# A change to a kernel

A Trainium2 kernel in raw Bass. Each change is traced through the code before it is run; then its result is given, and at the end why.

## The inputs

The reference program's inputs, by name, type and shape:

~~~text
x: float32 [8, 256, 128]
itok_B_0_2: int32 [8]
fside_Bx8_0: float32 [8, 8]
condB_sharedgateprob: float32 [8]
L0_cond_W1: float32 [128, 32]
L0_cond_b1: float32 [32]
L0_cond_v: float32 [32]
L0_ffn_ln1_g: float32 [128]
L0_ffn_ln1_b: float32 [128]
L0_ffn_w1: float32 [512, 128]
L0_ffn_b1: float32 [512]
L0_ffn_ln2_g: float32 [512]
L0_ffn_ln2_b: float32 [512]
L0_ffn_w2: float32 [128, 512]
L0_ffn_b2: float32 [128]
L1_cond_Wg: float32 [8, 128, 512]
L1_cond_Wu: float32 [8, 128, 512]
L1_cond_Wd: float32 [8, 512, 128]
L1_cond_Sg: float32 [128, 512]
L1_cond_Su: float32 [128, 512]
L1_cond_Sd: float32 [512, 128]
L1_ffn_w_gate: int32 [384, 128]
L1_ffn_w_up: int32 [384, 128]
L1_ffn_w_down: int32 [128, 384]
~~~

## The kernel

This version passes the check below. Parts that the changes do not touch are left out, as marked.

~~~python
from contextlib import ExitStack
import concourse.bass as bass
from concourse import mybir
F32 = mybir.dt.float32
F32R = mybir.dt.float32r
BF16 = mybir.dt.bfloat16
I32 = mybir.dt.int32
ALU = mybir.AluOpType
ACT = mybir.ActivationFunctionType
AX_X = mybir.AxisListType.X
P = 128
NEG = -1e30
LO = 32
LN_EPS = 1e-5
CLIP_EPS = 1e-5
QMAX = 127.0
ROUND = 12582912.0
STEP = 1.0 / 127.0
XB_SLOT = 32
Q1_SLOT = (14, 15)
EXP_SLOT = 8
GELU_SLOT = 22
TURN_BACK_SLOT = 22
ADD_SLOT = 23
CENTRE_SLOT = (23, 24, 26, 28)
NORM_SLOT = (24, 26, 28, 30)
MAX_SLOT = (25, 27, 29, 30)
ROUND_SLOT = (26, 28, 30, 31)
TURN_SLOT = (28, 31, 32, 34)
TAKE_SLOT = (29, 31, 32, 34)
FFN0_SLOT = (31, 32, 34, 35)
END = 39
FIRST_CENTRE = (23, 23, 23, 25)
FIRST_NORM = (24, 26, 28, 29)
FIRST_MAX = (25, 27, 28, 30)
FIRST_ROUND = (26, 28, 30, 31)
FIRST_TURN = (26, 28, 30, 31)
FIRST_TAKE = (27, 29, 32, 33)
# ... lines 39 to 41 left out
FIRST_SLOTS = (*((n,) for n in range(33)), (33, 34), (35, 36), (37, 38))
FFN_AT = (5, 7, 8)
LOW_DVE = (0, 2, 3, 6, 14, 15, 21, 25, 30, 35)
LAG = 5
LAST_LAG = 3
END_LAG = 2
IDLE_END = 2
RING = 6
EXPERTS_BEFORE = 4
HIGH_PRE = {3: (0, 1, 2), 4: (3, 4, 5), 9: (6,), 17: (7, 8), 22: (9, 10), 24: (11,)}
LOW_PE = {3: (0,), 9: (1, 2, 3, 4), 20: (5, 6, 7, 8), 24: (9, 10, 11)}
LOW_TAKE = {7: (0,), 9: (1,), 10: (2, 3), 17: (4,), 22: (5, 6), 24: (7, 8), 25: (9, 10), 26: (11,)}
IDLE_FIRST = 5
IDLE_AFTER = {0: 1, 2: 2, 7: 1, 8: 3}
IDLE_IN_BANK_OF = {26: (2, 9), 27: (2, 9), 28: (2, 9), 29: (1, 9), 38: (1, 10)}
SPLIT_FIRST = {3: (4, 0), 4: (4, 1), 7: (4, 2), 9: (5, 0), 12: (5, 1), 13: (5, 2), 15: (6, 0), 16: (6, 1), 17: (6, 2),
               18: (7, 0), 19: (7, 1), 20: (7, 2), 23: (8, 0), 26: (8, 1), 28: (8, 2)}
def at_least(eng, sem, value):
    if isinstance(value, int) and value <= 0:
        return
    eng.wait_ge(sem, value)
def build(nc, x, itok, fside, sgate, c_w1, c_b1, c_v, ln1_g, ln1_b, w1, b1, ln2_g, ln2_b, w2, b2,
          Wg, Wu, Wd, Sg, Su, Sd, w_gate, w_up, w_down, out):
    B, S, D = x.shape
    A = c_w1.shape[1]
    H = w1.shape[0]
    E, _, F = Wg.shape
    H1 = w_gate.shape[0]
    NX = E + 1
    NB = 2
    TT = NB * S
    NBLK = TT // P
    LB = S // P
    NT = B * S // TT
    FC = F // P
    HC = H // P
    GC = H1 // P
    NE = NX * FC
    WC = 3 * F
    assert D == P and TT == 512 and F == 512 and H == 512
    EXPERTS = [("expert", c) for c in range(NE)]
    MIDDLE = list(EXPERTS)
    for c, at in enumerate(FFN_AT):
        MIDDLE.insert(at, ("ffn", c))
    FFN = [("ffn", c) for c in range(GC)]
    SEQ = [EXPERTS] + [MIDDLE] * (NT - 2) + [EXPERTS + FFN] + [FFN]
    BASE = [sum(len(q) for q in SEQ[:t]) for t in range(NT + 2)]
    CHUNKS = BASE[NT + 1]
    TILE_OF = [t for t in range(NT + 1) for _ in SEQ[t]]
    def group(g):
        t = TILE_OF[g]
        kind, c = SEQ[t][g - BASE[t]]
        return (t, c // FC) if kind == "expert" else (t - 1, "ffn")
    FIRST_OF, LAST_OF = {}, {}
# ... lines 96 to 98 left out
    BANK = {k: 1 if k == (NT - 2, "ffn") else 0 if k[1] == "ffn" else k[1] % 2 for k in FIRST_OF}
    TAKEN = {k: n + 1 for n, k in enumerate(sorted((q for q in LAST_OF if q[1] != "ffn"), key=LAST_OF.get))}
    def last_user(k):
        earlier = [q for q in FIRST_OF if BANK[q] == BANK[k] and FIRST_OF[q] < FIRST_OF[k]]
        return max(earlier, key=FIRST_OF.get) if earlier else None
    DUE = []
# ... lines 105 to 114 left out
    def by_dve(g):
        t = TILE_OF[g]
        pos = g - BASE[t]
        if t == NT or t == NT - 1 and pos >= NE:
            return True
        return pos in (low_dve_first if t == 0 else LOW_DVE)
# ... lines 121 to 124 left out
    with ExitStack() as ctx:
        def sb(name, shape, dt=F32):
            return ctx.enter_context(nc.sbuf_tensor(name, shape, dt))
        def psum(name, shape, dt=F32):
            return ctx.enter_context(nc.psum_tensor(name, shape, dt))
        def sem(name):
            return ctx.enter_context(nc.semaphore(name))
        gate_ps = psum("gate_ps", [P, 2, TT])
        up_ps = psum("up_ps", [P, 2, TT])
        down_ps = psum("down_ps", [P, 2, TT])
        bank_a = psum("bank_a", [P, 512])
        bank_b = psum("bank_b", [P, 512])
        wx_hi = sb("wx_hi", [P, NX, WC], F32R)
        wx_lo = sb("wx_lo", [P, NX, WC], F32R)
        wf = sb("wf", [P, 3, H1], F32R)
        stage = sb("stage", [P, 2, WC])
        w1q = sb("w1q", [P, H], BF16)
        w2q = sb("w2q", [P, HC, D], BF16)
        cw1 = sb("cw1", [P, A])
        cw1_wide = sb("cw1_wide", [P, NBLK * (P + A)])
        cb1_all = sb("cb1_all", [P, 1])
        v_all = sb("v_all", [P, NB, LB])
        g1_bc = sb("g1_bc", [P, D])
        be1_bc = sb("be1_bc", [P, D])
        b1_bc = sb("b1_bc", [P, H])
        g2_bc = sb("g2_bc", [P, H])
        be2_bc = sb("be2_bc", [P, H])
        b2_bc = sb("b2_bc", [P, D])
        itok_bc = sb("itok_bc", [P, B], I32)
        fs_bc = sb("fs_bc", [P, B, E])
        sg_bc = sb("sg_bc", [P, B])
        zero = sb("zero", [P, 1], BF16)
        ident = sb("ident", [P, P])
        ident_bf = sb("ident_bf", [P, P], BF16)
        mask = sb("mask", [P, 3, LB, S], BF16)
# ... lines 160 to 198 left out
        tanhT = hid[:, 1, 0:P]
# ... lines 200 to 221 left out
        h_lo = sb("h_lo", [P, RING, TT], F32R)
        acc = sb("acc", [P, TT])
        neg_f32 = acc[0:LO + NB, 0:NB * P].rearrange("p (b q) -> p b q", b=NB)
        fT = sb("fT", [P, TT])
        y_hi = sb("y_hi", [P, TT], F32R)
        y_lo = sb("y_lo", [P, TT], F32R)
        small_in = sem("small_in")
        cw_in = sem("cw_in")
        wide_ok = sem("wide_ok")
        kinds_in = sem("kinds_in")
        ln1_in = sem("ln1_in")
        w12_in = sem("w12_in")
        wf_in = sem("wf_in")
        first_in = sem("first_in")
        raw_in = [[sem(f"raw_in{n}_{part}") for part in range(3)] for n in range(2)]
        const_ok = sem("const_ok")
        scal_ok = sem("scal_ok")
        wsum_ok = sem("wsum_ok")
        wmean_ok = sem("wmean_ok")
# ... lines 241 to 255 left out
        tanh_ok = sem("tanh_ok")
# ... lines 257 to 326 left out
        def low_done(g):
            mine = sum(by_dve(n) == by_dve(g) for n in range(g + 1))
            return (lo_dve_ok if by_dve(g) else lo_pool_ok), mine
        def slots_at(t, pos):
            return FIRST_SLOTS[pos] if t == 0 else (pos,)
        def low_bank(n):
            return (gate_ps[:, 0, :], gate_ps[:, 1, :], up_ps[:, 0, :])[n % 3]
        def ffn_out():
            return fT[:, :]
        ffn1_ps = (up_ps[:, 1, 0:H1], down_ps[:, 0, 0:H1], down_ps[:, 1, 0:H1])
        def ffn0_bank(t, j):
            return (bank_a, bank_a, gate_ps[:, 1, :], down_ps[:, 0, :])[j] if t == 0 else bank_a
        def turn_bank(t, j):
            return down_ps[:, 1, :] if t == 0 and j % 2 else bank_b[:, :]
        def x1T_bank(t, j=0):
            return up_ps[:, 0 if j == NBLK - 1 else 1, :] if t == 0 else bank_b[:, :]
        def half_cols(h):
            return slice(h * S, (h + 1) * S)
# ... lines 345 to 347 left out
        def last_rows(i):
            return slice((NT - 1) * NBLK + i * LB, (NT - 1) * NBLK + (i + 1) * LB)
        def last_turn_bank(i):
            return (bank_a[:, 0:S], gate_ps[:, (CHUNKS - 2) % 2, 0:S])[i]
        block = ctx.enter_context(nc.Block())
        def expert_dma(eng, e, part):
            st = stage[:, e % 2, part * F:(part + 1) * F]
            src = ((Wg, Wu, Wd)[part][e] if e < E else (Sg, Su, Sd)[part])
            if part == 2:
                st, src = st.rearrange("p (c d) -> p c d", c=FC), src.rearrange("(c p) d -> p c d", p=P)
            eng.dma_start(st, src).then_inc(raw_in[e % 2][part], 16)
        def expert_split(eng, e, parts=3):
            eng.wait_ge(whi_ok, 3 * e + parts)
            eng.wait_ge(wlo_ok, 3 * e + parts)
        @block.sync
        def _(sp):
            def store_rows(rows, done):
                sp.wait_ge(out_ok, done)
                sp.dma_start(out_tiles[:, rows, :], x1_all[:, rows, :]).then_inc(stored, 16)
            def store_tile(t):
                store_rows(slice(t * NBLK, (t + 1) * NBLK), t + 1)
            def load_tile(t):
                sp.wait_ge(x1_ok, NBLK * t)
                sp.wait_ge(bar_ok, t)
                sp.dma_start(xin[:, :, 0:D], x_tiles[:, t * NBLK:(t + 1) * NBLK, :]).then_inc(x_in, 16)
                sp.dma_start(itok_r[:, :], itok[t * NB:(t + 1) * NB].rearrange("(b o) -> b o", o=1))\
                    .then_inc(itok_in, 16)
            for h, arrived in enumerate((x_first_in, x_in)):
                sp.dma_start(xin[:, h * LB:(h + 1) * LB, 0:D], x_tiles[:, h * LB:(h + 1) * LB, :]).then_inc(arrived, 16)
            sp.dma_start(itok_bc[:, :], itok.partition_broadcast(P)).then_inc(kinds_in, 16)
            sp.dma_start(itok_r[:, :], itok[0:NB].rearrange("(b o) -> b o", o=1)).then_inc(itok_in, 16)
            sp.dma_start(w12[:, 0, :].rearrange("p (c d) -> p c d", c=HC),
                         w1.rearrange("(c p) d -> p c d", p=P)).then_inc(w12_in, 16)
            sp.dma_start(w12[:, 1, :], w2).then_inc(w12_in, 16)
            for e in range(2):
                for part in range(3):
                    expert_dma(sp, e, part)
            for n, wsrc in enumerate((w_gate, w_up)):
                sp.dma_start(wf_raw[:, n, :].bitcast(I32).rearrange("p (c d) -> p c d", c=GC),
                             wsrc.rearrange("(c p) d -> p c d", p=P)).then_inc(wf_in, 16)
            sp.dma_start(wf_raw[:, 2, :].bitcast(I32), w_down).then_inc(wf_in, 16)
            for dst, src in ((g1_bc, ln1_g), (be1_bc, ln1_b)):
                sp.dma_start(dst[:, :], src.partition_broadcast(P)).then_inc(ln1_in, 16)
            for dst, src in ((b1_bc, b1), (b2_bc, b2)):
                sp.dma_start(dst[:, :], src.partition_broadcast(P)).then_inc(small_in, 16)
            sp.dma_start(fs_bc[:, :, :], fside.partition_broadcast(P)).then_inc(small_in, 16)
            sp.dma_start(sg_bc[:, :], sgate.partition_broadcast(P)).then_inc(small_in, 16)
            for dst, src in ((g2_bc, ln2_g), (be2_bc, ln2_b)):
                sp.dma_start(dst[:, :], src.partition_broadcast(P)).then_inc(small_in, 16)
            for e in range(2, NX):
                for part in range(3):
                    expert_split(sp, e - 2, part + 1)
                    expert_dma(sp, e, part)
                if e == EXPERTS_BEFORE + 1:
                    load_tile(1)
            for t in range(1, NT - 1):
                load_tile(t + 1)
                store_tile(t - 1)
            store_tile(NT - 2)
            for i in range(2):
                store_rows(last_rows(i), NT + i)
            sp.wait_ge(stored, 16 * (NT + 1))
        def raw_count(e):
            return 16 * (e // 2 + 1)
        @block.gpsimd
        def _(pool):
            pool.memset(v_all[:, :, :], 0.0).then_inc(const_ok, 1)
            pool.memset(half[:, :], -0.5).then_inc(const_ok, 1)
            pool.memset(magic[:, 0:1], ROUND)
            pool.memset(magic[:, 1:2], -ROUND)
            pool.memset(ident[:, :], 0.0).then_inc(const_ok, 1)
            pool.memset(ident_bf[:, :], 0.0).then_inc(const_ok, 1)
            pool.memset(neg_f32, 0.0).then_inc(const_ok, 1)
            pool.memset(ones[:, :], 1.0).then_inc(const_ok, 1)
            pool.memset(xin[:, :, D:D + 1], 1.0).then_inc(const_ok, 1)
            pool.wait_ge(const_ok, 7)
            for m in (ident, ident_bf):
                pool.affine_select(out=m[:, :], in_=m[:, :], compare_op=ALU.not_equal, fill=1.0, base=0,
                                   pattern=[[-1, P]], channel_multiplier=1).then_inc(const_ok, 1)
            pool.affine_select(out=neg_f32, in_=neg_f32, compare_op=ALU.not_equal,
                               fill=-1.0, base=0, pattern=[[-1, NB], [0, P]], channel_multiplier=1)\
                .then_inc(neg_step, 1)
            pool.wait_ge(neg_step, 1)
            pool.affine_select(out=neg_f32, in_=neg_f32, compare_op=ALU.not_equal,
                               fill=-1.0, base=-LO, pattern=[[-1, NB], [0, P]], channel_multiplier=1)\
                .then_inc(const_ok, 1)
            pool.memset(zero[:, :], 0.0).then_inc(const_ok, 1)
            pool.iota(cnt_base[:, 0, :], pattern=[[P, LB]], base=1, channel_multiplier=1,
                      allow_small_or_imprecise_dtypes=True).then_inc(const_ok, 1)
            pool.iota(cnt_base[:, 1, :], pattern=[[-P, LB]], base=S, channel_multiplier=-1,
                      allow_small_or_imprecise_dtypes=True).then_inc(const_ok, 1)
            pool.memset(cnt_base[:, 2, :], float(S - 1)).then_inc(const_ok, 1)
            pool.wait_ge(const_ok, 14)
            zeros = zero[:, :].unsqueeze(1).to_broadcast([P, LB, S])
            pool.affine_select(out=mask[:, 0], in_=zeros, compare_op=ALU.is_ge, fill=NEG, base=0,
                               pattern=[[-P, LB], [1, S]], channel_multiplier=-1).then_inc(const_ok, 1)
            pool.affine_select(out=mask[:, 1], in_=zeros, compare_op=ALU.is_ge, fill=NEG, base=0,
                               pattern=[[P, LB], [-1, S]], channel_multiplier=1).then_inc(const_ok, 1)
            pool.affine_select(out=mask[:, 2], in_=zeros, compare_op=ALU.not_equal, fill=NEG, base=0,
                               pattern=[[P, LB], [-1, S]], channel_multiplier=1).then_inc(const_ok, 1)
            def layer0(slot, t):
                if slot == 1:
                    at_least(pool, itok_in, 16 * t + 16)
                    at_least(pool, mrow_ok, t)
                    pool.tensor_copy(kind_r[:, 2:3], itok_r[:, :]).then_inc(bar_step, 1)
                    at_least(pool, bar_step, 5 * t + 1)
                    pool.tensor_scalar(kind_r[:, 0:1], kind_r[:, 2:3], 0.0, None, ALU.is_equal)\
                        .then_inc(bar_step, 1)
                    pool.tensor_scalar(kind_r[:, 1:2], kind_r[:, 2:3], 1.0, None, ALU.is_equal)\
                        .then_inc(bar_step, 1)
                    at_least(pool, bar_step, 5 * t + 3)
                    pool.tensor_scalar(bar_r[:, 0:2], kind_r[:, 0:2], 1.0, -NEG, ALU.subtract, ALU.mult)\
                        .then_inc(bar_step, 1)
                    pool.tensor_tensor(kind_r[:, 3:4], kind_r[:, 0:1], kind_r[:, 1:2], ALU.add)\
                        .then_inc(bar_step, 1)
                    at_least(pool, bar_step, 5 * t + 5)
                    pool.tensor_scalar(bar_r[:, 2:3], kind_r[:, 3:4], NEG, None, ALU.mult).then_inc(bar_ok, 1)
                    at_least(pool, diff_ok, NB * t)
                if slot in (2, 3, 4) and t > 0:
                    for n in (2 * slot - 4, 2 * slot - 3):
                        b, k = n // 3, n % 3
                        ins = pool.tensor_scalar(kind_id[:, b, k, :], ident_bf[:, :], kind_all[:, k, t * NB + b:t * NB + b + 1],
                                                 None, ALU.mult)
                    ins.then_inc(kind_ok, 1)
                if slot == 11:
                    pool.wait_ge(v1_step, 2 * t + 2)
                    at_least(pool, ln1_ok, t)
                    pool.tensor_tensor(a1[:, :], v1[:, 1, :], half[:, :], ALU.pow).then_inc(a1_ok, 1)
                if slot == (14 if t == 0 else XB_SLOT):
                    at_least(pool, pool_ok, NB * t + NB)
                    pool.tensor_tensor(xb, xb, b2_bc[:, :].unsqueeze(1).to_broadcast([P, NBLK, D]), ALU.add)\
                        .then_inc(xb_ok, 1)
                if slot == 13:
                    at_least(pool, am1_step, 3 * t + 3)
                    at_least(pool, z_ok, NBLK * t)
                    at_least(pool, wmean_ok, 2)
                    pool.tensor_scalar(rs1[:, :], am1[:, 1, :], wdeq[:, 0:1], None, ALU.mult).then_inc(rs1_ok, 1)
                if slot == 22:
                    at_least(pool, ln2_ok, NBLK * t)
                    for i in range(2):
                        pair = slice(2 * i, 2 * i + 2)
                        pool.wait_ge(v2_ok, 2 * t + i + 1)
                        pool.tensor_tensor(a2[:, pair], v2[:, pair], half[:, pair], ALU.pow).then_inc(a2_ok, 1)
                if slot == 38:
                    at_least(pool, x1_ok, NBLK * t + NBLK)
                    pool.tensor_copy(x1_all[:, t * NBLK:(t + 1) * NBLK, :], x1[:, :, :]).then_inc(x1kept, 1)
            def ffn1_floats():
                pool.wait_ge(wf_in, 48)
                pool.tensor_copy(wf_raw, wf_raw.bitcast(I32)).then_inc(wfloat_ok, 1)
            def low(g):
                pool.wait_ge(hi_ok, g + 1)
                pool.tensor_tensor(h_lo[:, g % RING, :], prod[:, g % 3, :], h_hi[:, g % RING, :].bitcast(F32),
                                   ALU.subtract).then_inc(lo_pool_ok, 1)
            def tile(t, ahead):
                for pos in range(len(SEQ[t])):
                    g = BASE[t] + pos
                    if g >= 1 and not by_dve(g - 1):
                        low(g - 1)
                    if ahead is not None:
                        for slot in slots_at(t, pos):
                            layer0(slot, ahead)
# ... lines 509 to 520 left out
        def _(act):
            def split_high(e, part):
                cols = slice(part * F, (part + 1) * F)
                act.wait_ge(raw_in[e % 2][part], raw_count(e))
                act.activation(wx_hi[:, e, cols], stage[:, e % 2, cols], ACT.Copy).then_inc(whi_ok, 1)
            def low_take(n):
                act.wait_ge(wlo_ps, n + 1)
                act.activation(wx_lo[:, n // 3, (n % 3) * F:(n % 3 + 1) * F], low_bank(n), ACT.Copy)\
                    .then_inc(wlo_ok, 1)
            def layer0(slot, t):
                if slot == 1:
                    if t == 0:
                        for h in range(2):
                            act.wait_ge(xaT_ok, h + 1)
                            act.activation(xT[:, half_cols(h)], xaT_bank[h][:, half_cols(h)], ACT.Copy)\
                                .then_inc(xT_ok, 1)
                    else:
                        act.wait_ge(xaT_ok, t + 2)
                        act.activation(xT[:, :], bank_a[:, :], ACT.Copy).then_inc(xT_ok, 1)
                if slot == 3:
                    act.wait_ge(attn_ok, t + 1)
                    act.activation(tanhT, bank_b[:, 0:P], ACT.Tanh, bias=cb1_all[:, 0:1]).then_inc(tanh_ok, 1)
                if slot == 4 and t == 0:
                    act.wait_ge(prefix_ok, 1)
                    act.wait_ge(bar_ok, 1)
                    act.activation(mrow, pmax[:, 1:S + 1], ACT.Identity, bias=bar_r[:, 0:1]).then_inc(barred_ok, 1)
                    act.wait_ge(scol_ps, 1)
                    act.activation(scol[:, :], bank_a[:, 0:NBLK], ACT.Copy).then_inc(scol_ok, 1)
                if slot == 8:
                    act.wait_ge(scol_ok, t + 1)
                    for b in range(NB):
                        bank = (bank_a, bank_b)[b]
                        act.wait_ge(diff_ok, NB * t + b + 1)
                        for l in range(LB):
                            ins = act.activation(pT[:, b, l, :], bank[:, l * S:(l + 1) * S], ACT.Exp,
                                                 bias=scol[:, b * LB + l:b * LB + l + 1])
                        ins.then_inc(p_ok, 1)
                if slot in Q1_SLOT and not (t == 0 and slot == Q1_SLOT[1]):
# ... lines 559 to 564 left out
                if slot == Q1_SLOT[1] and t > 0:
                    act.wait_ge(q1f_ok, 2 * t + 1)
                    at_least(act, q2ps_ok, NBLK * t)
                    act.activation(q1[:, :, :], lnx[:, :, :], ACT.Identity, bias=magic[:, 1:2]).then_inc(q1_ok, 1)
                if slot == 17:
                    if t == 0:
                        for h in range(2):
                            act.wait_ge(q1ps_ok, h + 1)
                            act.activation(q1T[:, half_cols(h)], q1_bank[h][:, half_cols(h)], ACT.Identity,
                                           bias=magic[:, 1:2]).then_inc(q1T_ok, 1)
                    else:
                        act.wait_ge(q1ps_ok, t + 2)
# ... lines 577 to 607 left out
            def high(g):
                act.wait_ge(prod_ok, g + 1)
                at_least(act, down_ok, g - RING + 1)
                act.activation(h_hi[:, g % RING, :], prod[:, g % 3, :], ACT.Copy).then_inc(hi_ok, 1)
            def gate_silu(g):
                act.wait_ge(gate_ok, g + 1)
                if g >= 3:
                    act.wait_ge(*low_done(g - 3))
                step = STEP if group(g)[1] == "ffn" else 1.0
                act.activation(silu[:, g % 3, :], gate_ps[:, g % 2, :], ACT.Silu, scale=step).then_inc(silu_ok, 1)
            def mixture_high(t):
                act.wait_ge(read_ok, TAKEN[t, NX - 1])
                act.wait_ge(up_ok, BASE[t + 1])
                act.activation(y_hi[:, :], acc[:, :], ACT.Copy).then_inc(yhi_ok, 1)
            def ffn_take(t):
                act.wait_ge(down_ok, LAST_OF[t, "ffn"] + 1)
                at_least(act, fps_ok, t)
                act.activation(ffn_out(), down_ps[:, BANK[t, "ffn"], :], ACT.Copy, scale=STEP * STEP)\
                    .then_inc(fT_ok, 1)
            def last_take():
                act.wait_ge(down_ok, CHUNKS)
                act.wait_ge(ylo_ok, NT)
                for i in range(2):
                    cols = slice(i * S, (i + 1) * S)
                    act.activation(acc[:, cols], down_ps[:, BANK[NT - 1, "ffn"], cols], ACT.Copy, scale=STEP * STEP)\
                        .then_inc(fT_ok, 1)
            def tile(t, ahead):
                for pos in range(len(SEQ[t])):
# ... lines 636 to 643 left out
                    if 0 < t < NT - 1 and DUE[g - 2] < LAST_OF[t - 1, "ffn"] <= DUE[g - 1]:
                        ffn_take(t - 1)
                    if ahead is not None and pos != GELU_SLOT:
                        for slot in slots_at(t, pos):
                            layer0(slot, ahead)
                    if t == 0 and pos in SPLIT_FIRST:
                        split_high(*SPLIT_FIRST[pos])
                if ahead is not None:
                    layer0(END, ahead)
                if t < NT - 1:
                    high(BASE[t + 1] - 1)
            act.dma_start(cw1[:, :], c_w1).then_inc(cw_in, 16)
            for n in range(NBLK):
                act.dma_start(cb1_all[n * A:(n + 1) * A, :], c_b1.rearrange("(a o) -> a o", o=1)).then_inc(first_in, 16)
            act.wait_ge(const_ok, 1)
            for n in range(NBLK):
                act.dma_start(v_all[n * A:(n + 1) * A, n // LB, n % LB:n % LB + 1],
                              c_v.rearrange("(a o) -> a o", o=1)).then_inc(first_in, 16)
            act.wait_ge(const_ok, 2)
            act.activation(warm[:, :], half[:, 0:1], ACT.Exp)
            act.wait_ge(const_ok, 10)
            act.activation(neg_sel[:, :, :], neg_f32, ACT.Copy).then_inc(neg_ok, 1)
            act.activation(mrow_two[:, :].rearrange("p (b q) -> p b q", b=NB), neg_f32, ACT.Copy,
                           scale=0.0).then_inc(neg_ok, 1)
            act.activation(neg_ident[:, :], ident[:, :], ACT.Copy, scale=-1.0).then_inc(neg_ok, 1)
            for slot in range(END + 1):
                if slot == 3:
                    act.wait_ge(first_in, 16 * 2 * NBLK)
                layer0(slot, 0)
                if slot == 8:
                    act.activation(warm[:, :], half[:, 0:1], ACT.Gelu)
                for n in LOW_TAKE.get(slot, ()):
                    low_take(n)
                for n in HIGH_PRE.get(slot, ()):
                    split_high(n // 3, n % 3)
                if slot == 22:
                    act.wait_ge(wfT_ok, 3)
# ... lines 681 to 683 left out
            for t in range(NT):
                tile(t, t + 1 if t + 1 < NT else None)
            mixture_high(NT - 1)
            high(BASE[NT] - 1)
# ... lines 688 to 696 left out
        def _(dve):
            def kinds():
# ... lines 699 to 701 left out
                for k in range(2):
                    dve.tensor_scalar(kind_all[:, k, :], itok_f[:, :], float(k), None, ALU.is_equal)\
                        .then_inc(scal_ok, 1)
                dve.wait_ge(scal_ok, 4)
                dve.tensor_scalar(kind_all[:, 2, :], kind_all[:, 0, :], -1.0, 1.0, ALU.mult, ALU.add)\
                    .then_inc(scal_ok, 1)
                dve.wait_ge(scal_ok, 5)
                dve.tensor_tensor(kind_all[:, 2, :], kind_all[:, 2, :], kind_all[:, 1, :], ALU.subtract)\
                    .then_inc(scal_ok, 1)
            def wide_weights():
                dve.memset(cw1_wide[:, :], 0.0).then_inc(wide_ok, 1)
                dve.wait_ge(cw_in, 16)
                dve.wait_ge(wide_ok, 1)
                dve.tensor_copy(cw1_wide[:, :].rearrange("p (j c) -> p j c", j=NBLK)[:, :, 0:A],
                                cw1[:, :].unsqueeze(1).to_broadcast([P, NBLK, A])).then_inc(wide_ok, 1)
            def first_kind_id():
                dve.wait_ge(const_ok, 10)
                dve.wait_ge(scal_ok, 6)
                for b in range(NB):
                    for k in range(3):
                        ins = dve.tensor_scalar(kind_id[:, b, k, :], ident_bf[:, :], kind_all[:, k, b:b + 1], None,
                                                ALU.mult)
                ins.then_inc(kind_ok, 3)
            def counts():
                dve.wait_ge(const_ok, 14)
                dve.wait_ge(scal_ok, 6)
                dve.tensor_tensor(cnt_all[:, :, :], kind_all[:, 0, :].unsqueeze(2).to_broadcast([P, B, LB]),
                                  cnt_base[:, 0, :].unsqueeze(1).to_broadcast([P, B, LB]), ALU.mult)\
                    .then_inc(scal_ok, 1)
                for k in (1, 2):
                    dve.wait_ge(scal_ok, 5 + 2 * k)
                    dve.tensor_tensor(cnt_tmp[:, :, :], kind_all[:, k, :].unsqueeze(2).to_broadcast([P, B, LB]),
                                      cnt_base[:, k, :].unsqueeze(1).to_broadcast([P, B, LB]), ALU.mult)\
                        .then_inc(scal_ok, 1)
                    dve.wait_ge(scal_ok, 6 + 2 * k)
                    dve.tensor_tensor(cnt_all[:, :, :], cnt_all[:, :, :], cnt_tmp[:, :, :], ALU.add)\
                        .then_inc(scal_ok, 1)
            def mixture_scalars():
                dve.wait_ge(small_in, 16 * 6)
                dve.tensor_scalar(one_m_sg[:, :], sg_bc[:, :], -1.0, 1.0, ALU.mult, ALU.add).then_inc(scal_ok, 1)
                dve.tensor_copy(coef_all[:, :, E], sg_bc[:, :]).then_inc(scal_ok, 1)
                dve.wait_ge(scal_ok, 13)
                dve.tensor_tensor(coef_all[:, :, 0:E], fs_bc[:, :, :],
                                  one_m_sg[:, :].unsqueeze(2).to_broadcast([P, B, E]), ALU.mult)\
                    .then_inc(scal_ok, 1)
                dve.wait_ge(scal_ok, 14)
            def sum_weights():
                dve.wait_ge(w12_in, 32)
                for n in range(2):
                    ins = dve.tensor_reduce(absum[:, n:n + 1], w12[:, n, :], AX_X, ALU.add,
                                            apply_absolute_value=True)
                ins.then_inc(wsum_ok, 1)
            def quantise_weights():
# ... lines 755 to 764 left out
                for n in range(2):
                    dve.wait_ge(wmean_ok, 3 + n)
                    dve.tensor_scalar(raw[:, n, :], raw[:, n, :], -1.0, ROUND, ALU.max, ALU.add).then_inc(wq_ok, 1)
            def transposed_quantised():
                dve.wait_ge(wqT_ok, 2)
                for n, dst in enumerate((w1q[:, :], w2q[:, :, :].rearrange("p c d -> p (c d)"))):
                    ins = dve.tensor_scalar(dst, down_ps[:, n, :], ROUND, None, ALU.subtract)
                ins.then_inc(wqT_read, 2)
            def layer0(slot, t):
# ... lines 774 to 781 left out
                if slot == 5:
                    dve.wait_ge(bar_ok, t + 1)
                    dve.wait_ge(prefix_ok, t + 1)
                    if t > 0:
                        dve.wait_ge(scol_ps, t + 1)
                        dve.tensor_copy(scol[:, :], bank_a[:, 0:NBLK]).then_inc(scol_ok, 1)
                        dve.wait_ge(diff_ok, NB * t)
                        dve.tensor_scalar(mrow, pmax[:, 1:S + 1], bar_r[:, 0:1], None, ALU.add).then_inc(barred_ok, 1)
                    dve.wait_ge(scan_ok, t + 1)
                    dve.tensor_tensor(cmax, pmax[:, 0:S], smax[:, 2:S + 2], ALU.max).then_inc(max_step, 1)
                if slot == 6:
                    dve.wait_ge(barred_ok, t + 1)
                    dve.scalar_tensor_tensor(out=mrow, in0=smax[:, 1:S + 1], scalar=bar_r[:, 1:2],
                                             in1=mrow, op0=ALU.add, op1=ALU.max).then_inc(max_step, 1)
                    dve.wait_ge(max_step, 2 * t + 2)
                    dve.wait_ge(neg_ok, 3)
# ... lines 798 to 806 left out
                if slot == 10:
# ... lines 808 to 820 left out
                    dve.scalar_tensor_tensor(out=v1[:, 0, :], in0=den[:, :], scalar=LN_EPS, in1=den[:, :],
                                             op0=ALU.mult, op1=ALU.mult).then_inc(v1_step, 1)
                if slot == 11:
                    at_least(dve, bns_ok, t + 1)
# ... lines 825 to 829 left out
                    at_least(dve, a1_ok, t)
                    dve.tensor_tensor(v1[:, 1, :], mv[:, :, 1], v1[:, 0, :], ALU.add).then_inc(v1_step, 1)
                    at_least(dve, x1kept, t)
                    at_least(dve, xhi_ok, t)
# ... lines 834 to 861 left out
                for j in range(NBLK):
                    if slot == (18, 19, 20, 21)[j]:
# ... lines 864 to 866 left out
                        dve.scalar_tensor_tensor(out=hid[:, j, :], in0=(bank_b, bank_a)[j % 2][:, :],
                                                 scalar=rs1[:, j:j + 1], in1=b1_bc[:, :], op0=ALU.mult,
                                                 op1=ALU.add).then_inc(z_ok, 1)
                for i in range(2):
                    if slot == GELU_SLOT:
# ... lines 872 to 890 left out
                for j in range(NBLK):
                    if slot == (FIRST_NORM if t == 0 else NORM_SLOT)[j]:
# ... lines 893 to 895 left out
                        dve.scalar_tensor_tensor(out=hid[:, j, :], in0=hid[:, j, :], scalar=a2[:, j:j + 1],
                                                 in1=be2_bc[:, :], op0=ALU.mult, op1=ALU.add).then_inc(ln2_ok, 1)
                for j in range(NBLK):
                    if slot == (FIRST_MAX if t == 0 else MAX_SLOT)[j]:
                        dve.wait_ge(ln2_ok, NBLK * t + j + 1)
                        dve.tensor_reduce(am2[:, 0, j:j + 1], hid[:, j, :], AX_X, ALU.max,
                                          apply_absolute_value=True).then_inc(am2_step, 1)
                        n = 13 * t + 3 * j
                        dve.wait_ge(am2_step, n + 1)
                        dve.tensor_scalar(am2[:, 1, j:j + 1], am2[:, 0, j:j + 1], CLIP_EPS, 1.0 / QMAX, ALU.max,
                                          ALU.mult).then_inc(am2_step, 1)
                        dve.wait_ge(am2_step, n + 2)
                        dve.reciprocal(am2[:, 2, j:j + 1], am2[:, 1, j:j + 1]).then_inc(am2_step, 1)
# ... lines 909 to 912 left out
                if blocks:
# ... lines 914 to 916 left out
                    for j in blocks:
                        dve.scalar_tensor_tensor(out=x1[:, j, :], in0=ffn0_bank(t, j)[:, j * D:(j + 1) * D],
                                                 scalar=rs2[:, j:j + 1], in1=xb[:, j, :], op0=ALU.mult,
                                                 op1=ALU.add).then_inc(x1_ok, 1)
                if slot == 38 and t == 0:
                    dve.wait_ge(xhi_first_ok, 1)
# ... lines 923 to 929 left out
            def low(g):
                dve.wait_ge(hi_ok, g + 1)
                dve.tensor_tensor(h_lo[:, g % RING, :], prod[:, g % 3, :], h_hi[:, g % RING, :].bitcast(F32),
                                  ALU.subtract).then_inc(lo_dve_ok, 1)
            def split_low(e, part):
                cols = slice(part * F, (part + 1) * F)
                dve.wait_ge(whi_ok, 3 * e + part + 1)
                dve.tensor_tensor(wx_lo[:, e, cols], stage[:, e % 2, cols], wx_hi[:, e, cols].bitcast(F32),
                                  ALU.subtract).then_inc(wlo_ok, 1)
            def multiply(g):
                dve.wait_ge(silu_ok, g + 1)
                dve.wait_ge(up_ok, g + 1)
                dve.tensor_tensor(prod[:, g % 3, :], silu[:, g % 3, :], up_ps[:, g % 2, :], ALU.mult)\
                    .then_inc(prod_ok, 1)
# ... lines 944 to 958 left out
            def mixture_low(t):
                dve.wait_ge(yhi_ok, t + 1)
                dve.tensor_tensor(y_lo[:, :], acc[:, :], y_hi[:, :].bitcast(F32), ALU.subtract).then_inc(ylo_ok, 1)
            def output(t):
                dve.wait_ge(fps_ok, t + 1)
                dve.wait_ge(x1kept, t + 1)
                rows = x1_all[:, t * NBLK:(t + 1) * NBLK, :]
                dve.tensor_tensor(rows, bank_b[:, :].rearrange("p (j d) -> p j d", j=NBLK), rows, ALU.add)\
                    .then_inc(out_ok, 1)
            def last_output():
                dve.wait_ge(x1kept, NT)
                for i in range(2):
                    dve.wait_ge(fps_ok, NT + i)
                    rows = x1_all[:, last_rows(i), :]
                    dve.tensor_tensor(rows, last_turn_bank(i).rearrange("p (j d) -> p j d", j=LB), rows, ALU.add)\
                        .then_inc(out_ok, 1)
            def take(first, last):
                for k in sorted(TAKEN, key=TAKEN.get):
                    if first < LAST_OF[k] <= last:
                        mix(*k)
# ... lines 979 to 1019 left out
            for t in range(NT):
                tile(t, t + 1 if t + 1 < NT else None)
            low(BASE[NT] - 1)
            multiply(BASE[NT])
            multiply(BASE[NT] + 1)
            low(BASE[NT])
            multiply(BASE[NT] + 2)
            low(BASE[NT] + 1)
            low(BASE[NT] + 2)
            output(NT - 2)
            last_output()
        @block.tensor
        def _(pe):
            def mean_weights():
                pe.wait_ge(wsum_ok, 1)
                pe.matmul(down_ps[:, 1, 0:2], ones[:, :], absum[:, :], start=True, stop=True).then_inc(wsum_ok, 1)
            def transpose_ffn0():
                pe.wait_ge(wq_ok, 2)
                for n in range(2):
                    for c in range(HC):
                        ins = pe.transpose(down_ps[:, n, c * P:(c + 1) * P], w12[:, n, c * P:(c + 1) * P], ident[:, :])
                    ins.then_inc(wqT_ok, 1)
            def transpose_ffn1():
                pe.wait_ge(wfloat_ok, 1)
                for n in range(3):
                    for c in range(GC):
                        ins = pe.transpose(ffn1_ps[n][:, c * P:(c + 1) * P], wf_raw[:, n, c * P:(c + 1) * P],
                                           ident[:, :])
                    ins.then_inc(wfT_ok, 1)
            def split_low(n):
                e, cols = n // 3, slice((n % 3) * F, (n % 3 + 1) * F)
                pe.wait_ge(raw_in[e % 2][n % 3], raw_count(e))
                at_least(pe, wlo_ok, n - 2)
                pe.matmul(low_bank(n), ident[:, :], stage[:, e % 2, cols], start=True, stop=False)
                pe.wait_ge(whi_ok, n + 1)
                pe.matmul(low_bank(n), neg_ident[:, :], wx_hi[:, e, cols], start=False, stop=True)\
                    .then_inc(wlo_ps, 1)
            def layer0(slot, t):
# ... lines 1058 to 1075 left out
                if slot == 3:
                    pe.wait_ge(tanh_ok, t + 1)
                    for l in range(LB):
                        ins = pe.matmul(bank_b[0:NB, l * P:(l + 1) * P], v_all[:, :, l], tanhT, start=True, stop=True)
                    ins.then_inc(srow_ps, 1)
                    pe.matmul(bank_a[:, 0:NBLK], tanhT, v_all[:, :, :].rearrange("p b l -> p (b l)"), start=True,
                              stop=True).then_inc(scol_ps, 1)
                if slot == 7:
                    pe.wait_ge(scol_ok, t + 1)
# ... lines 1085 to 1122 left out
                for j in range(NBLK):
                    if slot == (18, 18, 19, 20)[j]:
# ... lines 1125 to 1127 left out
                        pe.matmul((bank_b, bank_a)[j % 2][:, :], q1T[:, j * P:(j + 1) * P], w1q[:, :],
                                  start=True, stop=True).then_inc(z_ps, 1)
                for j in range(NBLK):
                    if slot == (FIRST_TURN if t == 0 else TURN_SLOT)[j]:
# ... lines 1132 to 1167 left out
            def halves(dst, w_hi, w_lo, m_hi, m_lo, first, last):
                pe.matmul(dst, w_hi, m_hi, start=first, stop=False)
                ins = pe.matmul(dst, w_hi, m_lo, start=False, stop=last and w_lo is None)
                if w_lo is not None:
                    ins = pe.matmul(dst, w_lo, m_hi, start=False, stop=last)
                return ins
            def gate_up(g):
# ... lines 1175 to 1192 left out
                if kind == "expert" and c == 0:
                    pe.matmul(gate_ps[:, g % 2, :], w[0][0], m[0], start=True, stop=False)
                    pe.matmul(gate_ps[:, g % 2, :], w[0][1], m[0], start=False, stop=False)
                    pe.wait_ge(xlo_ok, t + 1)
                    pe.matmul(gate_ps[:, g % 2, :], w[0][0], m[1], start=False, stop=True).then_inc(gate_ok, 1)
                else:
                    halves(gate_ps[:, g % 2, :], *w[0], *m, True, True).then_inc(gate_ok, 1)
                at_least(pe, prod_ok, g - 1)
                halves(up_ps[:, g % 2, :], *w[1], *m, True, True).then_inc(up_ok, 1)
            def down(g):
                t = TILE_OF[g]
# ... lines 1204 to 1221 left out
                else:
                    w = wf[:, 2, c * P:(c + 1) * P], None
                    first, last = c == 0, c == GC - 1
                halves(down_ps[:, BANK[k], :], *w, h_hi[:, n, :], h_lo[:, n, :], first, last).then_inc(down_ok, 1)
            def turn_back(t):
                pe.wait_ge(fT_ok, t + 1)
                if t < NT - 2:
                    pe.wait_ge(z_ok, NBLK * (t + 2) + NBLK - 1)
                for j in range(NBLK):
                    ins = pe.transpose(bank_b[:, j * P:(j + 1) * P], ffn_out()[:, j * P:(j + 1) * P], ident[:, :])
                ins.then_inc(fps_ok, 1)
            def last_turn_back():
                for i in range(2):
                    pe.wait_ge(fT_ok, NT + i)
                    for j in range(LB):
                        ins = pe.transpose(last_turn_bank(i)[:, j * P:(j + 1) * P],
                                           acc[:, (i * LB + j) * P:(i * LB + j + 1) * P], ident[:, :])
                    ins.then_inc(fps_ok, 1)
            def downs(first, last):
                for g in range(first, last + 1):
                    down(g)
            def tile(t, ahead):
                for pos in range(len(SEQ[t])):
# ... lines 1245 to 1250 left out
                    downs(since + 1, DUE[g])
                    if ahead is not None:
                        for slot in slots_at(t, pos):
                            layer0(slot, ahead)
                    if 0 < t < NT - 1 and pos == TURN_BACK_SLOT:
                        turn_back(t - 1)
            def idle(n, bank):
                for _ in range(n):
                    pe.matmul(bank[:, 0:P], ones[:, :], ones[:, :], start=True, stop=True)
            pe.wait_ge(const_ok, 6)
            idle(IDLE_FIRST, up_ps[:, 1, :])
            pe.wait_ge(const_ok, 10)
            for slot in range(END):
                if slot == 2:
                    pe.wait_ge(wide_ok, 2)
                if slot == 3:
                    pe.wait_ge(const_ok, 17)
                    pe.wait_ge(first_in, 16 * 2 * NBLK)
                    pe.wait_ge(neg_ok, 3)
                if slot == 18:
                    pe.wait_ge(wqT_read, 2)
                layer0(slot, 0)
                if slot == 3:
                    mean_weights()
                if slot == 9:
                    transpose_ffn0()
                if slot == 20:
                    transpose_ffn1()
                for n in LOW_PE.get(slot, ()):
                    split_low(n)
                idle(IDLE_AFTER.get(slot, 0), up_ps[:, 1, :])
                if slot in IDLE_IN_BANK_OF:
# ... lines 1283 to 1286 left out
            for t in range(NT):
                tile(t, t + 1 if t + 1 < NT else None)
            downs(DUE[-1] + 1, BASE[NT] - 2)
            pe.wait_ge(silu_ok, BASE[NT] - 1)
# ... lines 1291 to 1299 left out
_INS = ["x", "itok_B_0_2", "fside_Bx8_0", "condB_sharedgateprob", "L0_cond_W1", "L0_cond_b1", "L0_cond_v",
# ... lines 1301 to 1303 left out
def kernel(**inputs):
# ... lines 1305 to 1309 left out
    for name in _INS:
        a = np.ascontiguousarray(inputs[name])
        arrays[f"in_{name}"] = a
        args.append(nc.dram_tensor(f"in_{name}", a.shape, mybir.dt.from_np(a.dtype), kind="ExternalInput").ap())
    out = nc.dram_tensor("out_0", arrays["in_x"].shape, F32, kind="ExternalOutput").ap()
# ... lines 1315 to 1318 left out
~~~

## The check

Each version is built for the chip and then run in the instruction-level simulator with its race detector on. The run must end, and the outputs must be finite and agree with the reference within bounds. A version can fail by a data race, a semaphore race, a deadlock, NaN or inf, wrong values, a read of memory that it has not written, or a refusal by the build. The simulator fills memory that was never written with NaN and refuses most reads of bytes that still belong to an earlier tile.

## Change 1, to the kernel above

~~~diff
--- before.py
+++ after.py
@@ -142,7 +142,9 @@
         w2q = sb("w2q", [P, HC, D], BF16)
         cw1 = sb("cw1", [P, A])
         cw1_wide = sb("cw1_wide", [P, NBLK * (P + A)])
-        cb1_all = sb("cb1_all", [P, 1])
+        bv = sb("bv", [A, 2])
+        bv_all = sb("bv_all", [P, 2])
+        own_block = sb("own_block", [P, NBLK])
         v_all = sb("v_all", [P, NB, LB])
         g1_bc = sb("g1_bc", [P, D])
         be1_bc = sb("be1_bc", [P, D])
@@ -228,6 +230,7 @@
         small_in = sem("small_in")
         cw_in = sem("cw_in")
         wide_ok = sem("wide_ok")
+        bv_ps = sem("bv_ps")
         kinds_in = sem("kinds_in")
         ln1_in = sem("ln1_in")
         w12_in = sem("w12_in")
@@ -411,7 +414,6 @@
             return 16 * (e // 2 + 1)
         @block.gpsimd
         def _(pool):
-            pool.memset(v_all[:, :, :], 0.0).then_inc(const_ok, 1)
             pool.memset(half[:, :], -0.5).then_inc(const_ok, 1)
             pool.memset(magic[:, 0:1], ROUND)
             pool.memset(magic[:, 1:2], -ROUND)
@@ -420,7 +422,7 @@
             pool.memset(neg_f32, 0.0).then_inc(const_ok, 1)
             pool.memset(ones[:, :], 1.0).then_inc(const_ok, 1)
             pool.memset(xin[:, :, D:D + 1], 1.0).then_inc(const_ok, 1)
-            pool.wait_ge(const_ok, 7)
+            pool.wait_ge(const_ok, 6)
             for m in (ident, ident_bf):
                 pool.affine_select(out=m[:, :], in_=m[:, :], compare_op=ALU.not_equal, fill=1.0, base=0,
                                    pattern=[[-1, P]], channel_multiplier=1).then_inc(const_ok, 1)
@@ -437,7 +439,7 @@
             pool.iota(cnt_base[:, 1, :], pattern=[[-P, LB]], base=S, channel_multiplier=-1,
                       allow_small_or_imprecise_dtypes=True).then_inc(const_ok, 1)
             pool.memset(cnt_base[:, 2, :], float(S - 1)).then_inc(const_ok, 1)
-            pool.wait_ge(const_ok, 14)
+            pool.wait_ge(const_ok, 13)
             zeros = zero[:, :].unsqueeze(1).to_broadcast([P, LB, S])
             pool.affine_select(out=mask[:, 0], in_=zeros, compare_op=ALU.is_ge, fill=NEG, base=0,
                                pattern=[[-P, LB], [1, S]], channel_multiplier=-1).then_inc(const_ok, 1)
@@ -539,7 +541,7 @@
                         act.activation(xT[:, :], bank_a[:, :], ACT.Copy).then_inc(xT_ok, 1)
                 if slot == 3:
                     act.wait_ge(attn_ok, t + 1)
-                    act.activation(tanhT, bank_b[:, 0:P], ACT.Tanh, bias=cb1_all[:, 0:1]).then_inc(tanh_ok, 1)
+                    act.activation(tanhT, bank_b[:, 0:P], ACT.Tanh, bias=bv_all[:, 0:1]).then_inc(tanh_ok, 1)
                 if slot == 4 and t == 0:
                     act.wait_ge(prefix_ok, 1)
                     act.wait_ge(bar_ok, 1)
@@ -653,22 +655,18 @@
                 if t < NT - 1:
                     high(BASE[t + 1] - 1)
             act.dma_start(cw1[:, :], c_w1).then_inc(cw_in, 16)
-            for n in range(NBLK):
-                act.dma_start(cb1_all[n * A:(n + 1) * A, :], c_b1.rearrange("(a o) -> a o", o=1)).then_inc(first_in, 16)
+            act.dma_start(bv[:, 0:1], c_b1.rearrange("(a o) -> a o", o=1)).then_inc(first_in, 16)
+            act.dma_start(bv[:, 1:2], c_v.rearrange("(a o) -> a o", o=1)).then_inc(first_in, 16)
             act.wait_ge(const_ok, 1)
-            for n in range(NBLK):
-                act.dma_start(v_all[n * A:(n + 1) * A, n // LB, n % LB:n % LB + 1],
-                              c_v.rearrange("(a o) -> a o", o=1)).then_inc(first_in, 16)
-            act.wait_ge(const_ok, 2)
             act.activation(warm[:, :], half[:, 0:1], ACT.Exp)
-            act.wait_ge(const_ok, 10)
+            act.wait_ge(const_ok, 9)
             act.activation(neg_sel[:, :, :], neg_f32, ACT.Copy).then_inc(neg_ok, 1)
             act.activation(mrow_two[:, :].rearrange("p (b q) -> p b q", b=NB), neg_f32, ACT.Copy,
                            scale=0.0).then_inc(neg_ok, 1)
             act.activation(neg_ident[:, :], ident[:, :], ACT.Copy, scale=-1.0).then_inc(neg_ok, 1)
             for slot in range(END + 1):
                 if slot == 3:
-                    act.wait_ge(first_in, 16 * 2 * NBLK)
+                    act.wait_ge(wide_ok, 4)
                 layer0(slot, 0)
                 if slot == 8:
                     act.activation(warm[:, :], half[:, 0:1], ACT.Gelu)
@@ -710,12 +708,20 @@
                     .then_inc(scal_ok, 1)
             def wide_weights():
                 dve.memset(cw1_wide[:, :], 0.0).then_inc(wide_ok, 1)
+                dve.wait_ge(const_ok, 8)
+                dve.tensor_reduce(own_block[:, :], ident[:, :].rearrange("p (j a) -> p j a", j=NBLK), AX_X, ALU.add)\
+                    .then_inc(wide_ok, 1)
                 dve.wait_ge(cw_in, 16)
-                dve.wait_ge(wide_ok, 1)
+                dve.wait_ge(wide_ok, 2)
                 dve.tensor_copy(cw1_wide[:, :].rearrange("p (j c) -> p j c", j=NBLK)[:, :, 0:A],
                                 cw1[:, :].unsqueeze(1).to_broadcast([P, NBLK, A])).then_inc(wide_ok, 1)
+                dve.wait_ge(bv_ps, 1)
+                dve.tensor_copy(bv_all[:, :], down_ps[:, 0, 0:2]).then_inc(wide_ok, 1)
+                dve.wait_ge(wide_ok, 4)
+                dve.tensor_scalar(v_all[:, :, :].rearrange("p b l -> p (b l)"), own_block[:, :], bv_all[:, 1:2], None,
+                                  ALU.mult).then_inc(wide_ok, 1)
             def first_kind_id():
-                dve.wait_ge(const_ok, 10)
+                dve.wait_ge(const_ok, 9)
                 dve.wait_ge(scal_ok, 6)
                 for b in range(NB):
                     for k in range(3):
@@ -723,7 +729,7 @@
                                                 ALU.mult)
                 ins.then_inc(kind_ok, 3)
             def counts():
-                dve.wait_ge(const_ok, 14)
+                dve.wait_ge(const_ok, 13)
                 dve.wait_ge(scal_ok, 6)
                 dve.tensor_tensor(cnt_all[:, :, :], kind_all[:, 0, :].unsqueeze(2).to_broadcast([P, B, LB]),
                                   cnt_base[:, 0, :].unsqueeze(1).to_broadcast([P, B, LB]), ALU.mult)\
@@ -1030,6 +1036,10 @@
             last_output()
         @block.tensor
         def _(pe):
+            def repeat_small():
+                pe.wait_ge(first_in, 16 * 2)
+                pe.matmul(down_ps[:, 0, 0:2], ident[0:A, 0:A].unsqueeze(1).to_broadcast([A, NBLK, A]), bv[:, :], start=True,
+                          stop=True).then_inc(bv_ps, 1)
             def mean_weights():
                 pe.wait_ge(wsum_ok, 1)
                 pe.matmul(down_ps[:, 1, 0:2], ones[:, :], absum[:, :], start=True, stop=True).then_inc(wsum_ok, 1)
@@ -1257,19 +1267,21 @@
             def idle(n, bank):
                 for _ in range(n):
                     pe.matmul(bank[:, 0:P], ones[:, :], ones[:, :], start=True, stop=True)
-            pe.wait_ge(const_ok, 6)
+            pe.wait_ge(const_ok, 5)
             idle(IDLE_FIRST, up_ps[:, 1, :])
-            pe.wait_ge(const_ok, 10)
+            pe.wait_ge(const_ok, 9)
             for slot in range(END):
                 if slot == 2:
-                    pe.wait_ge(wide_ok, 2)
+                    pe.wait_ge(wide_ok, 3)
                 if slot == 3:
-                    pe.wait_ge(const_ok, 17)
-                    pe.wait_ge(first_in, 16 * 2 * NBLK)
+                    pe.wait_ge(const_ok, 16)
+                    pe.wait_ge(wide_ok, 5)
                     pe.wait_ge(neg_ok, 3)
                 if slot == 18:
                     pe.wait_ge(wqT_read, 2)
                 layer0(slot, 0)
+                if slot == 0:
+                    repeat_small()
                 if slot == 3:
                     mean_weights()
                 if slot == 9:
~~~

### Trace

1. The hunks in order:
   - Buffers: `cb1_all` goes; `bv` [A,2], `bv_all` [P,2] and `own_block` [P,NBLK] arrive, all F32.
   - Semaphores: `bv_ps` is added.
   - Pool: the `v_all` memset, with its `const_ok` increment, goes; waits 7 and 14 become 6 and 13.
   - ACT slot 3: the Tanh bias becomes `bv_all[:, 0:1]`.
   - ACT prologue: eight small DMAs become two into `bv`; the `const_ok` waits of 1 and 2 become one wait of 1; 10 becomes 9; the slot 3 wait becomes `wide_ok` 4.
   - DVE `wide_weights`: adds `own_block`, `bv_all` and `v_all`; `wide_ok` now reaches 5. `first_kind_id` waits 9 and `counts` waits 13.
   - PE: `repeat_small` writes `down_ps[:, 0, 0:2]` after slot 0; `const_ok` waits 6, 10, 17 become 5, 9, 16; `wide_ok` waits become 3 and 5.

2. Count `const_ok` again. The Pool increments after the change are half 1, ident memset 2, ident_bf memset 3, neg_f32 4, ones 5, xin 6. Then come ident select 7, ident_bf select 8, the second neg select 9, zero 10, two iotas 11 and 12, `cnt_base[:, 2]` 13, and masks 14, 15, 16. The two magic memsets increment nothing, as before. `pool.wait_ge(const_ok, 6)` covers every memset before the selects, and the wait of 13 covers `zero`. Every visible producer is on Pool, so the values do not mix engines.

3. Consumers of `const_ok`. ACT at 1 reads `half`, which is increment 1. ACT at 9 reads `neg_f32` and `ident`, completed by 9 and 7. PE at 5 uses `ones`, increment 5. PE at 9 has ident. PE slot 3 at 16 has all masks; a leftover 17 would have hung, and the printed line was changed. `first_kind_id` at 9 reads `ident_bf`, ready at 8; `counts` at 13 reads `cnt_base`, ready at 13. DVE's new wait of 8 precedes a read of `ident`, ready at 7. All printed thresholds follow the shift by one.

4. Sizes. `TT == 512` with `NB = 2` gives S = 256, LB = 2, NBLK = 4. The old `cb1_all` was filled on NBLK*A partitions and read on all 128 by the Tanh, so A = 32. The rearrangement of `ident` into j = 4 gives groups of 32, matching A.

5. Values of `own_block`. Summing `ident[p, 32j:32j+32]` yields 1 only where p // 32 = j. For p = 0 it is (1,0,0,0), for p = 70 it is (0,0,1,0), for p = 127 it is (0,0,0,1). Input is [P,4,32] and output [P,4], a free-axis reduction, which VectorE does.

6. Values of `bv_all`. The stationary operand is `ident[0:A, 0:A]` repeated four times, so column m = 32j + a holds a 1 at row a. Output [m, n] is `bv[a, n]`: partition 70 receives bv[6]. Column 0 is `c_b1` and column 1 is `c_v`, matching the old row copies. Only partitions 0 to 31 contribute, and `bv` has exactly A rows, so no unwritten row enters the sum. The contraction is with ones and zeros in fp32.

7. Is the operand shape legal? Output is [128, 2] inside one 2 KiB bank; both inputs are SBUF F32, starting at partition 0. Dim 0 of the stationary operand steps one row, and the later dims, step 0 count 4 and step 1 count 32, stay inside the partition. The Trainium skill, "SBUF — State Buffer", says partitions come from dim 0 alone and later dims are element steps, so the repetition is expressible. It does not say whether the builder dislikes a three-dim stationary fp32 operand with a zero step; that remains a small risk.

8. Values of `v_all`. The old DMA put `c_v` for n = 0..3 at rows 32n, position (n // 2, n % 2). The flattening `p b l -> p (b l)` gives index 2b + l = n. The product `own_block[p, n] * bv_all[p, 1]` equals `c_v` on block n and 0 elsewhere, for n = 0, 2 and 3 alike. The multiplication writes all four columns on every partition, so the missing memset leaves no unwritten bytes.

9. `wide_ok` trace. Memset 1, reduce 2, `cw1_wide` copy 3, `bv_all` copy 4, `v_all` 5. DVE waits 2 before overwriting part of the zeroed tile, covering the memset. It waits 4 before reading `bv_all` as a pointer scalar, as "VectorE: DVE Perf Modes" demands for a same-engine read after write; `own_block` is covered by the earlier 2. PE slot 2 waits 3 for the weights, ACT slot 3 waits 4 for the bias, PE slot 3 waits 5 for `v_all`. All increments come from DVE, each threshold from one place in its order.

10. DMA waits. Each DMA adds 16 to `first_in`, two in all, and PE waits `16 * 2`, the full total, so both columns have landed. Columns 0 and 1 of `bv` do not overlap. The old waits of 128 at slot 3 are gone on ACT and PE; none of the printed lines still asks for more than 32.

11. Does a loop of waits form? DVE stops at `bv_ps` 1. PE reaches `repeat_small` after `layer0(0, 0)`, needing `const_ok` 9 and `first_in` 32. Pool reaches 9 without waiting on DVE, and ACT issues both DMAs before any wait. The body of `layer0` slot 0 on PE is left out; if it needed a DVE product issued after `wide_weights`, a cycle would close. The printed `wide_ok` wait at slot 2 and the ACT `xaT_ok` take at slot 1 show transposed x being made before slot 2. The call order on DVE is also left out, so this rests on what is printed.

12. PSUM bank of `down_ps[:, 0]`. The write is ordered before the DVE read by `bv_ps`. The next printed PE writer there is `transpose_ffn0` at slot 9; PE waited `wide_ok` 5 at slot 3, past the read at 4. The idle matmuls after slot 0 use `up_ps[:, 1]`, and `mean_weights` uses bank 1 after that wait. Slot 3's own outputs use `bank_a` and `bank_b`. Does the first transposed x use the same bank? `xaT_bank` is defined in left-out lines. An overlap with it would be a race with the ACT take, but nothing printed shows one.

13. Space and neighbours. Buffers grow by 28 bytes per partition before padding; the total cannot be formed. One semaphore more has to fit with the printed set in the 256 on the core, of which some are reserved, and it likely does. `v_all` is first read on PE at slot 3, behind the wait of 5, and `bv_all` is read on DVE and on ACT, each behind 4.

14. Weighing: counts, layout and values all agree. The riskiest new access is DVE's read of `down_ps[:, 0, 0:2]`, closed by `dve.wait_ge(bv_ps, 1)` before it and PE's `pe.wait_ge(wide_ok, 5)` after it. The residue is the hidden `xaT_bank` choice and acceptance of the repeated stationary operand. A pass is forecast.

Verdict before the run: it passes the check (chance of passing: 80 in 100).

### Result

The version was refused by the build.

~~~text
AssertionError: matmul: the stationary operand (lhsT) lowers to [[128, 32], [0, 4], [1, 32]], which must be a [K, M] pattern with exactly one free dimension (got 3 dims including the partition dim); slice or rearrange lhsT so its free dims merge (the compiler back end: "RHS AP can only have one free dimension")
  line 1327, in kernel: build(nc, *args, out)
  line 1037, in build: @block.tensor
  line 1284, in _: repeat_small()
  line 1041, in repeat_small: pe.matmul(down_ps[:, 0, 0:2], ident[0:A, 0:A].unsqueeze(1).to_broadcast([A, NBLK, A]), bv[:, :], start=True,
~~~

## Trying a fix

The message refuses the stationary operand of the matmul in `repeat_small`, because its pattern `[[128, 32], [0, 4], [1, 32]]` has two free dimensions where one is allowed. The first pair is 32 rows of `ident`, 128 elements apart. `unsqueeze(1).to_broadcast([A, NBLK, A])` supplies the other two, step 0 count 4 and step 1 count 32. They cannot merge, since a zero step followed by a run of 32 is no single constant step. The added `pe.matmul` line set this off; step 7 kept it as a small risk.

A repair needs the four identity copies laid out as 128 adjacent columns, plus a wait for them. ACT can write them once `const_ok` is 9, before it waits on PE. `fT` has its first printed use much later, so it can hold them without more space. No other printed matmul repeats its stationary operand.

~~~diff
--- before.py
+++ after.py
@@ -232,4 +232,5 @@
         wide_ok = sem("wide_ok")
         bv_ps = sem("bv_ps")
+        repeat_ok = sem("repeat_ok")
         kinds_in = sem("kinds_in")
         ln1_in = sem("ln1_in")
@@ -661,4 +662,6 @@
             act.activation(warm[:, :], half[:, 0:1], ACT.Exp)
             act.wait_ge(const_ok, 9)
+            act.activation(fT[0:A, 0:P].rearrange("p (j a) -> p j a", j=NBLK),
+                           ident[0:A, 0:A].unsqueeze(1).to_broadcast([A, NBLK, A]), ACT.Copy).then_inc(repeat_ok, 1)
             act.activation(neg_sel[:, :, :], neg_f32, ACT.Copy).then_inc(neg_ok, 1)
             act.activation(mrow_two[:, :].rearrange("p (b q) -> p b q", b=NB), neg_f32, ACT.Copy,
@@ -1039,5 +1042,6 @@
             def repeat_small():
                 pe.wait_ge(first_in, 16 * 2)
-                pe.matmul(down_ps[:, 0, 0:2], ident[0:A, 0:A].unsqueeze(1).to_broadcast([A, NBLK, A]), bv[:, :], start=True,
+                pe.wait_ge(repeat_ok, 1)
+                pe.matmul(down_ps[:, 0, 0:2], fT[0:A, 0:P], bv[:, :], start=True,
                           stop=True).then_inc(bv_ps, 1)
             def mean_weights():
~~~

`fT[0:A, 0:P]` lowers to 32 partitions and one run of 128 columns, which meets the stated rule, and ACT's copy keeps zeros and ones exact. `repeat_ok` orders the read after the write, and ACT reaches that write on Pool's increments alone, so no cycle closes. One semaphore is added. The risks are a left-out early use of `fT`, a left-out use of `down_ps[:, 0]` by the first transpose, and DVE's hidden call order. A pass is more likely than not. Chance of passing: 77 in 100.

The patched version passed the check.

The run confirms that the build accepts `fT[0:A, 0:P]` and that the outputs agree; the patched version was not run on a chip. The patch cures the fault and keeps every part of the change. It gives up a little freedom: PE now waits for an ACT copy after slot 0. That `fT` is free so early rests in part on left-out lines; the race detector reported no conflict there.

## Why change 1 failed

The deciding rule comes from the message, which quotes the compiler back end: a stationary operand is a [K, M] pattern with exactly one free dimension. These two free dimensions would merge only if the outer step equalled the extent of the inner run, and a step of 0 never equals an extent of 32. Before the change DMAs wrote the four copies of `c_b1` and `c_v`, and no printed matmul repeated its stationary operand.

On a chip. The build refuses this version, so no program exists and nothing reaches a chip.

The trace in hindsight. Step 7 went wrong. It wrote the pattern out correctly, "step 0 count 4 and step 1 count 32", then took it as expressible because "partitions come from dim 0 alone", a rule about which partitions are reached, not about how many free dimensions a stationary operand may have. The doubt it named was left as "a small risk", and step 14 forecast a pass.

The printed code gave a hint: the other printed stationary operands, such as `ident[:, :]`, `neg_ident[:, :]`, `tanhT` and `wf[:, 2, c * P:(c + 1) * P]`, have one free dimension. The reshaped `v_all[:, :, :].rearrange("p b l -> p (b l)")` is a moving operand whose free dimensions merge. That is a hint, not the rule itself.

The patched version passed with the counts of steps 2, 3, 9 and 10 unchanged, and the hidden bank choice that step 12 left open brought no reported race.

To carry over. When a change feeds a matmul a broadcast or rearranged stationary operand, write out its [step, count] list and check that the free dimensions merge into one; a zero-step repetition ahead of a longer run does not, so the product needs another form, for example one that reads copies written side by side into a buffer first.
